# A change to a kernel

A Trainium2 kernel in Tile. Each change is traced through the code before it is run; then its result is given, and at the end why.

## The kernel

This version passes the check below.

~~~python
from contextlib import ExitStack
import concourse.bass as bass
import concourse.tile as tile
from concourse import mybir
from concourse.bass import ds, ts
from concourse.masks import make_identity, make_upper_triangular
from concourse._compat import with_exitstack
F32 = mybir.dt.float32
I32 = mybir.dt.int32
U32 = mybir.dt.uint32
AF = mybir.ActivationFunctionType
ALU = mybir.AluOpType
AX = mybir.AxisListType
P = 128
HEADS = 16
HD = 16
LN_EPS = 1e-5
DEN_EPS = 1e-6
@with_exitstack
def kernel_body(
    ctx: ExitStack,
    tc: tile.TileContext,
    x: bass.AP,
    wq: bass.AP,
    wk: bass.AP,
    wv: bass.AP,
    wo: bass.AP,
    bq: bass.AP,
    bk: bass.AP,
    bv: bass.AP,
    bo: bass.AP,
    rw: bass.AP,
    w1: bass.AP,
    b1: bass.AP,
    w2: bass.AP,
    b2: bass.AP,
    out: bass.AP,
):
    nc = tc.nc
    B, S, D = x.shape
    E, _, F = w1.shape
    TB = 512
    NT = TB // P
    NCC = D // P
    NFC = F // P
    NB = S // TB
    NG = 4
    HH = HEADS // 2
    W = 32
    ST = 256
    NS = ST // P
    ROUND_ENDS = (3, 4, 6, 8, 10, 12, 14, NB * B)
    ROUNDS = []
    for n in ROUND_ENDS:
        upto = max(0, -(-(2 * n * TB - E * (ST - 1)) // ST))
        if n == NB * B:
            upto = (2 * n * TB + E * (ST - 1)) // ST
        ROUNDS.append(upto - sum(ROUNDS))
    CAP = NB * B * TB + ST
    SPARE = E * CAP
    T = NB * B * TB
    R = D + 4
    const = ctx.enter_context(tc.tile_pool(name="const", bufs=1))
    wpool = ctx.enter_context(tc.tile_pool(name="weights", bufs=1))
    att = ctx.enter_context(tc.tile_pool(name="att", bufs=1))
    grp = ctx.enter_context(tc.tile_pool(name="grp", bufs=2))
    moe = ctx.enter_context(tc.tile_pool(name="moe", bufs=2))
    small = ctx.enter_context(tc.tile_pool(name="small", bufs=2))
    dram = ctx.enter_context(tc.tile_pool(name="dram", bufs=1, space=bass.MemoryType.DRAM))
    psum = ctx.enter_context(tc.tile_pool(name="psum", bufs=7, space=bass.MemoryType.PSUM))
    ps_s = ctx.enter_context(tc.tile_pool(name="ps_s", bufs=1, space=bass.MemoryType.PSUM))
    in_order = ctx.enter_context(ExitStack())
    in_order.enter_context(tc.manual_schedule(engines={mybir.EngineType.SP}))
    def bank(shape, name):
        return psum.tile(shape, F32, tag="ps", name=name)
    blocks = [(b, i * TB) for b in range(B) for i in range(NB)]
    def load_x(n: int):
        b, s0 = blocks[n]
        xt = att.tile([P, NT, D], F32, tag="x", bufs=4, name=f"x_{n}")
        step = P if n == 0 else TB
        for i in range(0, TB, step):
            (nc.sync if n == 0 and i // P % 2 == 0 else nc.scalar).dma_start(
                xt[:, i // P : (i + step) // P, :],
                x[b, s0 + i : s0 + i + step, :].rearrange("(t p) d -> p t d", p=P),
            )
        return xt
    xs = {0: load_x(0)}
    def load_square(w, name, queue, more=0):
        t = wpool.tile([P, NCC, D + more], F32, tag=name, name=name)
        queue.dma_start(t[:, :, 0:D], w.rearrange("(cc p) o -> p cc o", p=P))
        return t
    rw_sb = const.tile([P, NCC, E], F32, tag="rw", name="rw_sb")
    nc.scalar.dma_start(rw_sb, rw.rearrange("(cc p) e -> p cc e", p=P))
    wk_sb = load_square(wk, "wk_sb", nc.scalar)
    bk_sb = const.tile([P, NCC], F32, tag="bk", name="bk_sb")
    nc.sync.dma_start(bk_sb, bk)
    wq_sb = load_square(wq, "wq_sb", nc.sync)
    bq_sb = const.tile([P, NCC], F32, tag="bq", name="bq_sb")
    nc.sync.dma_start(bq_sb, bq)
    wv_sb = load_square(wv, "wv_sb", nc.sync, E)
    bv_bc = const.tile([P, D], F32, tag="bv", name="bv_bc")
    nc.sync.dma_start(bv_bc, bv.partition_broadcast(P))
    bo_bc = const.tile([P, D], F32, tag="bo", name="bo_bc")
    nc.sync.dma_start(bo_bc, bo.partition_broadcast(P))
    wo_sb = load_square(wo, "wo_sb", nc.sync, E)
    b1_sb = const.tile([P, E * NFC], F32, tag="b1", name="b1_sb")
    nc.sync.dma_start(b1_sb, b1)
    ident = const.tile([P, P], F32, tag="ident", name="ident")
    make_identity(nc, ident)
    neghalf = const.tile([P, NT], F32, tag="neghalf", name="neghalf")
    nc.vector.memset(neghalf, -0.5)
    def ins_of(i):
        return getattr(i, "ins", i)
    BEHIND = mybir.DependencyInfo(
        mybir.DependencyClass.NoSync, mybir.DependencyReason.SCHED_ONLY
    )
    def follow(inst, other):
        tc.add_manual_dep(
            ins_of(inst), ins_of(other).name, BEHIND, reason="order of issue"
        )
    QUIET = ROUND_ENDS[0] + 2
    def layernorm(src, dst, root_of=None, power=False, behind=None, first=False, last=None):
        st = small.tile([P, NT, 6], F32, tag="st", name="st")
        mv = small.tile([P, NT, 2], F32, tag="mv", name="mv")
        for t in range(NT):
            i = nc.vector.bn_stats(st[:, t, :], src[:, t, :])
            if behind:
                follow(i, behind[0])
            nc.vector.bn_aggr(mv[:, t, :], st[:, t, :])
        rstd = small.tile([P, NT], F32, tag="rstd", name="rstd")
        i = nc.vector.tensor_scalar_add(rstd, mv[:, :, 1], LN_EPS)
        if last is not None:
            follow(i, last)
        if power:
            root = small.tile([P, NT], F32, tag="root", name="root")
            nc.gpsimd.tensor_tensor(root, rstd, neghalf, ALU.pow)
        else:
            half = small.tile([P, NT], I32, tag="half", name="half")
            nc.vector.tensor_single_scalar(
                half, rstd.bitcast(I32), 1, op=ALU.logical_shift_right
            )
            guess = small.tile([P, NT], I32, tag="guess", name="guess")
            nc.vector.tensor_scalar(guess, half, -1.0, float(0x5F3759DF), ALU.mult, ALU.add)
            root = guess.bitcast(F32)
            error = small.tile([P, NT], F32, tag="error", name="error")
            for _ in range(3):
                nc.vector.scalar_tensor_tensor(error, root, -0.5, root, ALU.mult, ALU.mult)
                nc.vector.tensor_tensor(error, error, rstd, ALU.mult)
                nc.vector.scalar_tensor_tensor(root, error, 1.5, root, ALU.add, ALU.mult)
        if root_of is not None:
            nc.vector.tensor_tensor(root_of, rstd, root, ALU.mult)
        rstd = root
        shift = small.tile([P, NT], F32, tag="shift", name="shift")
        i = nc.vector.scalar_tensor_tensor(
            shift, mv[:, :, 0], -1.0, rstd, ALU.mult, ALU.mult
        )
        if behind is not None:
            behind[:] = [i]
        for t in range(NT):
            if t % 2 and not first:
                nc.scalar.activation(
                    dst[:, t, :], src[:, t, :], AF.Identity,
                    bias=shift[:, t : t + 1], scale=rstd[:, t : t + 1],
                )
                continue
            nc.vector.tensor_scalar(
                dst[:, t, :], src[:, t, :], mv[:, t, 0:1], rstd[:, t : t + 1],
                ALU.subtract, ALU.mult,
            )
        return rstd
    entered = {}
    turn = []
    def enter(n: int):
        xt = xs.pop(n)
        xn = att.tile([P, NT, D], F32, tag="xn", bufs=2, name=f"xn_{n}")
        std = small.tile([P, NT], F32, tag="std", bufs=3, name=f"std_{n}")
        layernorm(xt, xn, std, n <= QUIET, turn if n <= QUIET else None, n == 0)
        nc.gpsimd.tensor_tensor(
            xt, xt, bo_bc.unsqueeze(1).to_broadcast([P, NT, D]), ALU.add
        )
        entered[n] = xt, xn, std
    enter(0)
    causal = const.tile([P, P], F32, tag="causal", name="causal")
    make_upper_triangular(nc, causal)
    ones = const.tile([P, P], F32, tag="ones", name="ones")
    nc.vector.memset(ones, 1.0)
    before = const.tile([P, P], F32, tag="before", name="before")
    nc.vector.tensor_tensor(before, causal, ident, ALU.subtract)
    own = const.tile([P, HH, HD], F32, tag="own", name="own")
    nc.gpsimd.memset(own, 1.0)
    nc.gpsimd.affine_select(
        out=own, in_=own, compare_op=ALU.is_ge, fill=0.0, base=0,
        pattern=[[-HD, HH], [0, HD]], channel_multiplier=1,
    )
    nc.gpsimd.affine_select(
        out=own, in_=own, compare_op=ALU.is_ge, fill=0.0, base=HD - 1,
        pattern=[[HD, HH], [0, HD]], channel_multiplier=-1,
    )
    heads = const.tile([P, NCC, W], F32, tag="heads", name="heads")
    nc.vector.memset(heads, 0.0)
    for m in range(NCC):
        nc.vector.tensor_copy(heads[:, m, m * HH : (m + 1) * HH], own[:, :, 0])
    spread = const.tile([P, NCC, HH, HD], F32, tag="spread", name="spread")
    nc.gpsimd.memset(spread, 0.0)
    for t in range(NT):
        nc.gpsimd.affine_select(
            out=spread, in_=spread, compare_op=ALU.not_equal, fill=1.0, base=-W * t,
            pattern=[[-HH, NCC], [-1, HH], [0, HD]], channel_multiplier=1,
        )
    parity = const.tile([P, 2], F32, tag="parity", name="parity")
    for par in range(2):
        nc.vector.tensor_reduce(parity[:, par : par + 1], own[:, par::2, 0], AX.X, ALU.add)
    prio = const.tile([P, E], F32, tag="prio", name="prio")
    for e in range(E):
        nc.vector.memset(prio[:, e : e + 1], float(E - e))
    NK = max(max(ROUNDS), CAP // ST + 1) + 1
    count = const.tile([P, NK], F32, tag="count", name="count")
    nc.gpsimd.iota(
        count, pattern=[[1, NK]], base=0, channel_multiplier=0,
        allow_small_or_imprecise_dtypes=True,
    )
    vpads = []
    for i in range(2):
        vp = const.tile([P, NT, HH, 2 * W], F32, tag=f"vpad{i}", name=f"vpad_{i}")
        nc.gpsimd.memset(vp, 0.0)
        vpads.append(vp)
    state_ps = ps_s.tile([P, NCC, 2, HD], F32, tag="state", name="state_ps")
    rows = dram.tile([SPARE + CAP, R], F32, tag="rows", name="rows")
    out_rows = out.rearrange("b s d -> (b s) d")
    none = const.tile([P, NS, R], F32, tag="none", name="none")
    nc.gpsimd.memset(none, 0.0)
    nc.gpsimd.memset(none[:, :, D : D + 1], float(T))
    token = const.tile([P, NT], F32, tag="token", name="token")
    nc.gpsimd.iota(
        token, pattern=[[P, NT]], base=0, channel_multiplier=1,
        allow_small_or_imprecise_dtypes=True,
    )
    writes = []
    stored = []
    added = [[]]
    AFTER = mybir.DependencyInfo(mybir.DependencyClass.Sync, mybir.DependencyReason.DATA)
    def apart(inst, key):
        tc.declare_no_dep(inst, group=key, reason="disjoint rows")
        tc.add_to_no_dep_group(key, inst)
    def after(inst, others):
        for o in others:
            tc.add_manual_dep(inst, o.name, AFTER, reason="rows written before")
    cleared = []
    def clear_rows():
        first = rows.rearrange("(e c) d -> e c d", c=CAP)[:, 0:ST, :]
        i = ins_of(nc.sync.dma_start(
            first.rearrange("e (p a) d -> p e (a d)", a=NS),
            none.rearrange("p a d -> p (a d)").unsqueeze(1).to_broadcast([P, E + 1, NS * R]),
        ))
        apart(i, "none")
        cleared.append(i)
    def transposed(src, dst, name):
        for cc in range(NCC):
            pt = bank([P, NT, P], f"pt_{name}")
            for t in range(NT):
                nc.tensor.transpose(pt[:, t, :], src[:, t, ts(cc, P)], ident)
            nc.scalar.copy(dst[:, cc, :], pt.rearrange("p t i -> p (t i)"))
    def elu1(ps, bias, dst):
        ex = att.tile([P, TB], F32, tag="ex", bufs=2, name="ex")
        nc.scalar.activation(ex, ps, AF.Exp, bias=bias)
        nc.scalar.activation(dst, ps, AF.Relu, bias=bias)
        nc.vector.scalar_tensor_tensor(dst, ex, 1.0, dst, ALU.min, ALU.add)
    made = {}
    divided = [None]
    zlast = [None]
    def centre_router():
        ps = bank([P, E], "ps_mean")
        for cc in range(NCC):
            nc.tensor.matmul(
                ps, ones, rw_sb[:, cc, :], start=(cc == 0), stop=(cc == NCC - 1)
            )
        for cc in range(NCC):
            nc.vector.scalar_tensor_tensor(
                wv_sb[:, cc, D : D + E], ps, -1.0 / D, rw_sb[:, cc, :], ALU.mult, ALU.add
            )
    borw = const.tile([P, E], F32, tag="borw", name="borw")
    def apply_router():
        for src, name in ((wo_sb, "wo"), (bo_bc.unsqueeze(1), "bo")):
            N = NCC if name == "wo" else 1
            pt = bank([P, NCC, N, P], f"pt_{name}")
            for oc in range(NCC):
                for c in range(N):
                    nc.tensor.transpose(pt[:, oc, c, :], src[:, c, ts(oc, P)], ident)
            turn = att.tile([P, NCC, N, P], F32, tag="ex", bufs=2, name=f"turned_{name}")
            nc.scalar.copy(turn, pt)
            po = bank([P, N, E], f"po_{name}")
            for c in range(N):
                for oc in range(NCC):
                    nc.tensor.matmul(
                        po[:, c, :], turn[:, oc, c, :], wv_sb[:, oc, D : D + E],
                        start=(oc == 0), stop=(oc == NCC - 1),
                    )
            dst = wo_sb[:, :, D : D + E] if name == "wo" else borw.unsqueeze(1)
            nc.vector.tensor_copy(dst, po)
    def stage_a(n: int):
        b, s0 = blocks[n]
        if n not in entered:
            enter(n)
            yield
        xt, xn, std = entered.pop(n)
        if n + 1 < len(blocks):
            xs[n + 1] = load_x(n + 1)
        xnT = att.tile([P, NCC, TB], F32, tag="xnT", name=f"xnT_{n}")
        transposed(xn, xnT, "xn")
        if n == 0:
            centre_router()
        yield
        qT = att.tile([P, NCC, TB], F32, tag="qT", name=f"qT_{n}")
        kT = att.tile([P, NCC, TB], F32, tag="kT", bufs=2, name=f"kT_{n}")
        for w, bias, dst in ((wk_sb, bk_sb, kT), (wq_sb, bq_sb, qT)):
            for m in range(NCC):
                pp = bank([P, TB], "pp")
                for cc in range(NCC):
                    nc.tensor.matmul(
                        pp, w[:, cc, ts(m, P)], xnT[:, cc, :],
                        start=(cc == 0), stop=(cc == NCC - 1),
                    )
                elu1(pp, bias[:, m : m + 1], dst[:, m, :])
            yield
        z = att.tile([P, NCC, TB], F32, tag="z", name=f"z_{n}")
        carry = small.tile([P, NCC], F32, tag="carry", name=f"carry_{n}")
        for m in range(NCC):
            nc.vector.tensor_tensor_scan(
                z[:, m, :], kT[:, m, :], kT[:, m, :],
                0.0 if s0 == 0 else zlast[0][:, m : m + 1], ALU.add, ALU.bypass,
            )
        nc.vector.tensor_copy(carry, z[:, :, TB - 1])
        zlast[0] = carry
        i = nc.vector.tensor_tensor(z, z, qT, ALU.mult)
        if n > 0:
            turn[:] = [i]
        vp = vpads[n % 2]
        vp_v = vp.rearrange("p t q (s d) -> p t q s d", s=4)[:, :, :, 0::3, :]
        share = small.tile([P, NT, E], F32, tag="share", bufs=3, name=f"share_{n}")
        for t in range(NT):
            pv = bank([P, D + E], "pv")
            for cc in range(NCC):
                nc.tensor.matmul(
                    pv, xnT[:, cc, ts(t, P)], wv_sb[:, cc, :],
                    start=(cc == 0), stop=(cc == NCC - 1),
                )
            nc.vector.tensor_tensor(
                vp_v[:, t],
                pv[:, 0:D].rearrange("p (q s d) -> p q s d", s=2, d=HD),
                bv_bc.rearrange("p (q s d) -> p q s d", s=2, d=HD),
                ALU.add,
            )
            nc.scalar.activation(
                share[:, t, :], pv[:, D : D + E], AF.Copy, scale=std[:, t : t + 1]
            )
        yield
        k_tok = att.tile([P, NT, D], F32, tag="k_tok", bufs=2, name=f"k_tok_{n}")
        for t2 in range(NT // 2):
            pk = bank([P, 2, D], "pk")
            for j in range(2):
                for m in range(NCC):
                    nc.tensor.transpose(
                        pk[:, j, ts(m, P)], kT[:, m, ts(2 * t2 + j, P)], ident
                    )
            nc.scalar.copy(k_tok[:, 2 * t2 : 2 * t2 + 2, :], pk)
        if n < QUIET:
            enter(n + 1)
        yield
        pd = bank([P, P], "pd")
        for m in range(NCC):
            for t in range(NT):
                nc.tensor.matmul(
                    pd[W * t : W * t + W, :], heads[:, m, :], z[:, m, ts(t, P)],
                    start=(m == 0), stop=(m == NCC - 1), skip_group_check=True,
                    tile_position=(0, W * t),
                )
        rden = small.tile([P, P], F32, tag="rden", name="rden")
        nc.vector.tensor_scalar_add(rden, pd, DEN_EPS)
        nc.vector.reciprocal(rden, rden)
        yield
        yield
        qs = att.tile([P, NCC, TB], F32, tag="qs", bufs=2, name=f"qs_{n}")
        prs = [bank([P, NCC, P], f"pr_{t}") for t in range(NT)]
        for m in range(NCC):
            for t in range(NT):
                part = slice(W * t, W * t + W)
                nc.tensor.matmul(
                    prs[t][:, m, :], spread[part, m], rden[part, :], start=True, stop=True,
                    tile_position=(W * t, 0),
                )
        for t in range(NT):
            divided[0] = nc.vector.tensor_tensor(
                qs[:, :, ts(t, P)], qT[:, :, ts(t, P)], prs[t], ALU.mult
            )
        made[n] = (xt, kT, qs, k_tok, vp, vp_v, share)
        yield
    summed = {}
    sstate = [None]
    def stage_b(n: int):
        b, s0 = blocks[n]
        xt, kT, qs, k_tok, vp, vp_v, share = made.pop(n)
        vT = att.tile([P, NCC, TB], F32, tag="vT", bufs=2, name=f"vT_{n}")
        if s0 == 0:
            st = small.tile([P, NCC, NG, 2 * HD], F32, tag="S", bufs=2, name=f"S_{n}")
            nc.vector.memset(st, 0.0)
            sstate[0] = st
        def scores(c):
            qM = att.tile([P, NCC, 2, P], F32, tag="qM", bufs=2, name="qM")
            for par in range(2):
                nc.scalar.activation(
                    qM[:, :, par, :], qs[:, :, ts(c, P)], AF.Copy,
                    scale=parity[:, par : par + 1],
                )
            at = att.tile([P, NG, NCC, 2, P], F32, tag="at", bufs=2, name="at")
            sc = [bank([P, NCC, 2, P], f"sc_{g}") for g in range(NG)]
            for m in range(NCC):
                for g in range(NG):
                    part = slice(W * g, W * g + W)
                    nc.tensor.matmul(
                        sc[g][:, m, :, :], kT[part, m, ts(c, P)], qM[part, m, :, :],
                        start=True, stop=True,
                    )
            for g in range(NG):
                nc.vector.tensor_tensor(
                    at[:, g].rearrange("p m r i -> p (m r) i"),
                    sc[g].rearrange("p m r i -> p (m r) i"),
                    causal.unsqueeze(1).to_broadcast([P, NCC * 2, P]),
                    ALU.mult,
                )
            return at
        yield
        at = scores(0)
        yield
        for c in range(NT):
            nxt = scores(c + 1) if c + 1 < NT else None
            yield
            st = sstate[0]
            pn = bank([P, NCC, P], "pn")
            for m in range(NCC):
                nc.tensor.matmul(
                    pn[:, m, :], st[:, m].rearrange("p g d -> p (g d)"), qs[:, m, ts(c, P)],
                    start=(m == 0), stop=False, skip_group_check=True,
                )
            for m in range(NCC):
                for par in range(2):
                    for g in range(NG):
                        nc.tensor.matmul(
                            pn[W * g : W * g + W, m, :],
                            vp[:, c, NG * m + g, W * par : W * par + W],
                            at[:, g, m, par, :],
                            start=False, stop=(par == 1), skip_group_check=True,
                            tile_position=(0, W * g),
                        )
            nc.scalar.copy(vT[:, :, ts(c, P)], pn)
            if s0 + (c + 1) * P < S:
                for m in range(NCC):
                    for g in range(NG):
                        nc.tensor.matmul(
                            state_ps[W * g : W * g + W, m],
                            k_tok[:, c, P * m + W * g : P * m + W * g + W],
                            vp_v[:, c, NG * m + g],
                            start=(s0 == 0 and c == 0 and m == 0), stop=True,
                            skip_group_check=True, tile_position=(0, W * g),
                        )
                st = small.tile(
                    [P, NCC, NG, 2 * HD], F32, tag="S", bufs=2, name=f"S_{n}_{c}"
                )
                nc.vector.tensor_tensor(
                    st,
                    state_ps.rearrange("p m r d -> p m (r d)").unsqueeze(2).to_broadcast(
                        [P, NCC, NG, 2 * HD]
                    ),
                    own.rearrange("p (g r) d -> p g (r d)", r=2).unsqueeze(1).to_broadcast(
                        [P, NCC, NG, 2 * HD]
                    ),
                    ALU.mult,
                )
                sstate[0] = st
            at = nxt
            yield
        summed[n] = (xt, vT, share)
    bases = const.tile([P, E], F32, tag="base", name="bases")
    nc.vector.tensor_scalar_mul(bases, count[:, 0:E], float(CAP))
    ends = const.tile([P, E, 2 * NT + 1], F32, tag="ends", name="ends")
    nc.vector.tensor_copy(ends[:, :, 0], bases)
    taken = const.tile([P, E], F32, tag="taken", name="taken")
    nc.vector.memset(taken, 0.0)
    keepone = const.tile([P, E, 2 * NT + 1], F32, tag="keepone", name="keepone")
    nc.vector.memset(keepone, 1.0)
    nc.vector.memset(keepone[:, :, 0:1], 0.0)
    def stage_c(n: int):
        b, s0 = blocks[n]
        xt, vT, lg = summed.pop(n)
        if n == 0:
            apply_router()
        x1 = xt
        nc.vector.tensor_tensor(
            lg, lg, borw.unsqueeze(1).to_broadcast([P, NT, E]), ALU.add
        )
        for t in range(NT):
            px = bank([P, D + E], "px")
            for cc in range(NCC):
                nc.tensor.matmul(
                    px, vT[:, cc, ts(t, P)], wo_sb[:, cc, :],
                    start=(cc == 0), stop=(cc == NCC - 1),
                )
            nc.vector.tensor_tensor(x1[:, t, :], px[:, 0:D], xt[:, t, :], ALU.add)
            nc.vector.tensor_tensor(lg[:, t, :], px[:, D : D + E], lg[:, t, :], ALU.add)
        i = ins_of(nc.scalar.dma_start(
            out[b, s0 : s0 + TB, :].rearrange("(t p) d -> p t d", p=P), x1
        ))
        apart(i, "out")
        stored.append(i)
        yield
        sel = small.tile([P, NT, 2, E], F32, tag="sel", name="sel")
        def wide(v):
            return v.unsqueeze(2).to_broadcast([P, NT, E])
        prio_b = prio.unsqueeze(1).to_broadcast([P, NT, E])
        tops = []
        for r in range(2):
            top = small.tile([P, NT], F32, tag=f"top{r}", name="top")
            nc.vector.tensor_reduce(top, lg, AX.X, ALU.max)
            eq = small.tile([P, NT, E], F32, tag=f"eq{r}", name="eq")
            nc.vector.tensor_tensor(eq, lg, wide(top), ALU.is_equal)
            nc.vector.tensor_tensor(eq, eq, prio_b, ALU.mult)
            first = small.tile([P, NT], F32, tag=f"first{r}", name="first")
            nc.vector.tensor_reduce(first, eq, AX.X, ALU.max)
            selected = nc.vector.tensor_tensor(
                sel[:, :, r, :], eq, wide(first), ALU.is_equal
            )
            if r == 0:
                nc.vector.scalar_tensor_tensor(
                    lg, sel[:, :, 0, :], -3.0e38, lg, ALU.mult, ALU.add
                )
            tops.append(top)
        yield
        xn2 = att.tile([P, NT, R], F32, tag="xn2", bufs=3, name=f"xn2_{n}")
        rstd = layernorm(
            x1, xn2[:, :, 0:D], last=selected if n == len(blocks) - 1 else None
        )
        ed = small.tile([P, NT], F32, tag="ed", name="ed")
        nc.vector.tensor_tensor(ed, tops[0], tops[1], ALU.subtract)
        nc.vector.tensor_tensor(ed, ed, rstd, ALU.mult)
        nc.scalar.activation(xn2[:, :, D + 2], ed, AF.Tanh, scale=0.5)
        nc.vector.tensor_scalar(
            xn2[:, :, D + 1], xn2[:, :, D + 2], -0.5, 0.5, ALU.mult, ALU.add
        )
        nc.vector.tensor_scalar_add(xn2[:, :, D], token, float(n * TB))
        chosen = small.tile([P, NT, E], F32, tag="chosen", name="chosen")
        nc.vector.tensor_tensor(
            chosen, sel[:, :, 0, :],
            count[:, 0:E].unsqueeze(1).to_broadcast([P, NT, E]), ALU.mult,
        )
        nc.vector.tensor_reduce(xn2[:, :, D + 3], chosen, AX.X, ALU.add)
        yield
        sel_f = sel.rearrange("p t k e -> p (t k e)")
        M = 2 * NT
        pc = bank([P, 2, M, E], "pc")
        i = nc.tensor.matmul(
            pc[:, 0].rearrange("p m e -> p (m e)"), before, sel_f, start=True, stop=True
        )
        if n == len(blocks) - 1:
            follow(i, multiplied[0])
        nc.tensor.matmul(
            pc[:, 1].rearrange("p m e -> p (m e)"), ones, sel_f, start=True, stop=True
        )
        nc.vector.tensor_copy(
            ends[:, :, 1 : M + 1].rearrange("p e m -> p m e"), pc[:, 1]
        )
        upto = small.tile([P, E, M + 1], F32, tag="upto", name="upto")
        nc.vector.tensor_tensor_scan(
            upto.rearrange("p e m -> p (e m)"), keepone.rearrange("p e m -> p (e m)"),
            ends.rearrange("p e m -> p (e m)"), 0.0, ALU.mult, ALU.add,
        )
        at_slot = small.tile([P, M, E], F32, tag="at_slot", name="at_slot")
        nc.vector.tensor_tensor(
            at_slot, pc[:, 0], upto[:, :, 0:M].rearrange("p e m -> p m e"), ALU.add
        )
        nc.vector.tensor_tensor(
            at_slot, at_slot, sel.rearrange("p t k e -> p (t k) e"), ALU.mult
        )
        slot_f = small.tile([P, M], F32, tag="slot_f", name="slot_f")
        nc.vector.tensor_reduce(slot_f, at_slot, AX.X, ALU.add)
        slots = small.tile([P, M], U32, tag="slots", name="slots")
        nc.vector.tensor_copy(slots, slot_f)
        nc.vector.tensor_copy(ends[:, :, 0], upto[:, :, M])
        for k in range(2):
            for t in range(NT):
                s = ins_of(nc.gpsimd.indirect_dma_start(
                    out=rows[:, :],
                    out_offset=bass.IndirectOffsetOnAxis(
                        ap=slots[:, 2 * t + k : 2 * t + k + 1], axis=0
                    ),
                    in_=xn2[:, t, :], in_offset=None,
                ))
                apart(s, "rows")
                after(s, cleared)
                writes.append(s)
        yield
    holding = []
    def plan(r: int):
        N = ROUNDS[r]
        last = r == len(ROUNDS) - 1
        num = small.tile([P, E], F32, tag="num", name="num")
        i = nc.vector.tensor_tensor(num, ends[:, :, 0], bases, ALU.subtract)
        if not last:
            follow(i, divided[0])
        J = CAP // ST
        steps = small.tile([P, J], F32, tag="steps", name="steps")
        nc.vector.tensor_scalar(
            steps, count[:, 0:J], float(ST), 0.0 if last else float(ST - 1), ALU.mult, ALU.add
        )
        more = small.tile([P, E, J], F32, tag="more", bufs=1, name="more")
        nc.vector.tensor_tensor(
            more, num.unsqueeze(2).to_broadcast([P, E, J]),
            steps.unsqueeze(1).to_broadcast([P, E, J]), ALU.is_gt,
        )
        have = small.tile([P, E], F32, tag="have", name="have")
        nc.vector.tensor_reduce(have, more, AX.X, ALU.add)
        nc.vector.tensor_tensor(have, have, taken, ALU.subtract)
        cum = small.tile([P, E], F32, tag="cum", name="cum")
        nc.vector.tensor_tensor_scan(cum, have, have, 0.0, ALU.add, ALU.bypass)
        take = small.tile([P, E], F32, tag="take", name="take")
        nc.vector.tensor_tensor(take, have, cum, ALU.subtract)
        nc.vector.tensor_scalar(take, take, float(N), 0.0, ALU.add, ALU.max)
        nc.vector.tensor_tensor(take, take, have, ALU.min)
        nc.vector.tensor_tensor_scan(cum, take, take, 0.0, ALU.add, ALU.bypass)
        row0 = small.tile([P, E], F32, tag="row0", name="row0")
        nc.vector.tensor_tensor(row0, take, cum, ALU.subtract)
        nc.vector.tensor_tensor(row0, row0, taken, ALU.add)
        nc.vector.scalar_tensor_tensor(row0, row0, float(ST), bases, ALU.mult, ALU.add)
        nc.vector.tensor_tensor(taken, taken, take, ALU.add)
        cnt = count[:, 0:N]
        hot = small.tile([P, N, E], F32, tag="hot", bufs=1, name="hot")
        nc.vector.tensor_tensor(
            hot, cum.unsqueeze(1).to_broadcast([P, N, E]),
            cnt.unsqueeze(2).to_broadcast([P, N, E]), ALU.is_le,
        )
        te = grp.tile([P, N], F32, tag="te", name=f"te_{r}")
        nc.vector.tensor_reduce(te, hot, AX.X, ALU.add)
        nc.vector.tensor_scalar_min(te, te, float(E - 1))
        nc.vector.tensor_tensor(
            hot, te.unsqueeze(2).to_broadcast([P, N, E]),
            count[:, 0:E].unsqueeze(1).to_broadcast([P, N, E]), ALU.is_equal,
        )
        prod = small.tile([P, N, E], F32, tag="prod", bufs=1, name="prod")
        nc.vector.tensor_tensor(
            prod, hot, row0.unsqueeze(1).to_broadcast([P, N, E]), ALU.mult
        )
        off = small.tile([P, N], F32, tag="off", name="off")
        nc.vector.tensor_reduce(off, prod, AX.X, ALU.add)
        nc.vector.scalar_tensor_tensor(off, cnt, float(ST), off, ALU.mult, ALU.add)
        behind = None
        if last:
            nc.vector.tensor_scalar(num, num, -float(ST), 0.0, ALU.add, ALU.max)
            nc.vector.tensor_tensor(num, num, bases, ALU.add)
            nc.vector.tensor_tensor(
                prod, hot, num.unsqueeze(1).to_broadcast([P, N, E]), ALU.mult
            )
            final = small.tile([P, N], F32, tag="final", bufs=1, name="final")
            nc.vector.tensor_reduce(final, prod, AX.X, ALU.add)
            nc.vector.tensor_tensor(final, off, final, ALU.min)
            behind = grp.tile([P, N], F32, tag="behind", bufs=1, name="behind")
            nc.vector.tensor_tensor(behind, off, final, ALU.subtract)
            off = final
            full = small.tile([P, N], F32, tag="full", name="full")
            nc.vector.tensor_tensor(
                full, cum[:, E - 1 : E].to_broadcast([P, N]), cnt, ALU.is_gt
            )
            nc.vector.scalar_tensor_tensor(off, off, -float(SPARE), full, ALU.add, ALU.mult)
            nc.vector.tensor_scalar_add(off, off, float(SPARE))
        where = grp.tile([P, 2, N], I32, tag="where", name=f"where_{r}")
        nc.vector.tensor_copy(where[:, 0, :], te)
        nc.vector.tensor_copy(where[:, 1, :], off)
        b1t = grp.tile([P, N, NFC], F32, tag="b1t", name=f"b1t_{r}")
        b1_v = b1_sb.rearrange("p (e f) -> p f e", f=NFC)
        for f in range(NFC):
            nc.vector.tensor_tensor(
                prod, hot, b1_v[:, f, :].unsqueeze(1).to_broadcast([P, N, E]), ALU.mult
            )
            nc.vector.tensor_reduce(b1t[:, :, f], prod, AX.X, ALU.add)
        if last:
            held = grp.tile([P, 1], I32, tag="held", bufs=1, name="held")
            nc.vector.tensor_copy(held, cum[:, E - 1 : E])
            holding.append(held)
        return where, te, b1t, behind
    plans = {}
    multiplied = [None]
    def slot_tiles(todo):
        state = {}
        def fetch_rows(j):
            r, k = todo[j]
            if r not in plans:
                plans[r] = plan(r)
            where, te, b1t, behind = plans[r]
            e = nc.sync.value_load(where[0:1, 0, k : k + 1], min_val=0, max_val=E - 1)
            row = nc.sync.value_load(
                where[0:1, 1, k : k + 1], min_val=0, max_val=SPARE
            )
            xs_t = moe.tile([P, NS, R], F32, tag="xs", bufs=3, name=f"xs_{r}_{k}")
            i = ins_of(nc.sync.dma_start(
                xs_t, rows[ds(row, ST), :].rearrange("(a p) d -> p a d", p=P)
            ))
            tc.add_to_no_dep_group("rows", i)
            after(i, writes[: 2 * NT * ROUND_ENDS[r]] + cleared)
            state[j] = {
                "e": e, "xs": xs_t, "bias": b1t[:, k, :], "te": te[:, k : k + 1],
                "behind": None if behind is None else behind[:, k : k + 1],
            }
        def fetch_in(j):
            w1t = moe.tile([P, NCC, F], F32, tag="w1", bufs=3, name=f"w1_{j}")
            nc.sync.dma_start(
                w1t, w1[ds(state[j]["e"], 1), :, :].rearrange("o (cc p) f -> p (o cc) f", p=P)
            )
            state[j]["w1"] = w1t
        def fetch_out(j):
            e = state[j]["e"]
            w2t = moe.tile([P, NFC, D], F32, tag="w2", bufs=3, name=f"w2_{j}")
            nc.sync.dma_start(
                w2t, w2[ds(e, 1), :, :].rearrange("o (fc p) d -> p (o fc) d", p=P)
            )
            b2t = moe.tile([P, D], F32, tag="b2", bufs=3, name=f"b2_{j}")
            nc.sync.dma_start(b2t, b2[ds(e, 1), :].to_broadcast([P, D]))
            state[j]["w2"], state[j]["b2"] = w2t, b2t
        def turned(j):
            xs_t = state[j]["xs"]
            xT = moe.tile([P, NCC, ST], F32, tag="xT", name="xT")
            pt = bank([P, NCC, NS, P], "pt_xs")
            for cc in range(NCC):
                for a in range(NS):
                    nc.tensor.transpose(pt[:, cc, a, :], xs_t[:, a, ts(cc, P)], ident)
            copied = nc.vector.tensor_copy(
                xT.rearrange("p c s -> p (c s)"), pt.rearrange("p c a s -> p (c a s)")
            )
            state[j]["xs"] = xT
            to = moe.tile([P, NS], U32, tag="to", bufs=10, name=f"to_{j}")
            follow(nc.vector.tensor_copy(to, xs_t[:, :, D]), copied)
            wt = moe.tile([P, NS], F32, tag="wt", bufs=6, name=f"wt_{j}")
            follow(nc.vector.scalar_tensor_tensor(
                wt, xs_t[:, :, D + 3], state[j]["te"], xs_t[:, :, D + 2],
                ALU.is_equal, ALU.mult,
            ), copied)
            nc.vector.tensor_tensor(wt, wt, xs_t[:, :, D + 1], ALU.add)
            if state[j]["behind"] is not None:
                nc.vector.scalar_tensor_tensor(
                    wt, token[:, 0:NS], state[j]["behind"], wt, ALU.is_ge, ALU.mult
                )
            state[j]["to"], state[j]["wt"] = to, wt
        def hidden(j):
            xT, w1t, bias = (state[j][key] for key in ("xs", "w1", "bias"))
            hT = moe.tile([P, NFC, ST], F32, tag="hT", name="hT")
            for f2 in range(NFC // 2):
                ph = bank([P, 2, ST], "ph")
                for i in range(2):
                    f = 2 * f2 + i
                    for cc in range(NCC):
                        multiplied[0] = nc.tensor.matmul(
                            ph[:, i, :], w1t[:, cc, ts(f, P)], xT[:, cc, :],
                            start=(cc == 0), stop=(cc == NCC - 1),
                        )
                for i in range(2):
                    f = 2 * f2 + i
                    nc.scalar.activation(
                        hT[:, f, :], ph[:, i, :], AF.Gelu, bias=bias[:, f : f + 1]
                    )
            state[j]["hT"] = hT
        def output(j, behind_rows):
            mine = state.pop(j)
            w2t, b2t, hT, to, wt = (mine[key] for key in ("w2", "b2", "hT", "to", "wt"))
            py = bank([P, NS, D], "py")
            for a in range(NS):
                for f in range(NFC):
                    multiplied[0] = nc.tensor.matmul(
                        py[:, a, :], hT[:, f, ts(a, P)], w2t[:, f, :],
                        start=(f == 0), stop=(f == NFC - 1),
                    )
            yt = moe.tile([P, NS, D], F32, tag="y", bufs=4, name=f"y_{j}")
            nc.vector.tensor_tensor(
                yt, py, b2t.unsqueeze(1).to_broadcast([P, NS, D]), ALU.add
            )
            for a in range(NS):
                nc.vector.tensor_scalar_mul(yt[:, a, :], yt[:, a, :], wt[:, a : a + 1])
            def store():
                mine = []
                finished = len(writes) == 2 * NT * len(blocks) and behind_rows
                for a in range(NS):
                    i = ins_of(nc.gpsimd.indirect_dma_start(
                        out=out_rows, in_=yt[:, a, :], in_offset=None, compute_op=ALU.add,
                        bounds_check=T - 1, oob_is_err=False,
                        out_offset=bass.IndirectOffsetOnAxis(ap=to[:, a : a + 1], axis=0),
                    ))
                    if finished:
                        tc.add_manual_dep(i, writes[-1].name, BEHIND, reason="order of issue")
                    apart(i, f"out{len(added)}")
                    tc.add_to_no_dep_group("out", i)
                    after(i, added[-1] + stored)
                    mine.append(i)
                added.append(mine)
            return store
        J = len(todo)
        LEAD = 3
        for j in range(min(LEAD, J)):
            fetch_rows(j)
            if j < LEAD - 1:
                fetch_in(j)
        fetch_out(0)
        yield
        turned(0)
        if J > 1:
            yield
        wait = []
        for j in range(J + 1):
            if j < J:
                hidden(j)
            if j + 1 < J:
                turned(j + 1)
            if j + LEAD - 1 < J:
                fetch_in(j + LEAD - 1)
            if j < J:
                yield
            if j > 0:
                wait.append(output(j - 1, len(writes) == 2 * NT * len(blocks)))
            while len(wait) > (j < J):
                wait.pop(0)()
            if j + 1 < J:
                fetch_out(j + 1)
            if j + LEAD < J:
                fetch_rows(j + LEAD)
            if j < J:
                yield
    begins = {n - 1: r for r, n in enumerate(ROUND_ENDS)}
    HOLD = 2
    class Work:
        def __init__(self, todo):
            self.todo = todo
            self.it = slot_tiles(todo)
            self.steps = 0
        def step(self, n=1):
            for _ in range(n):
                if next(self.it, "end") == "end":
                    return False
                self.steps += 1
            return True
    LIKELY = 2 * NB * B * TB // ST + E // 2
    todo = [(r, k) for r, c in enumerate(ROUNDS) for k in range(c)]
    work = Work(todo[:LIKELY])
    open_tiles = 0
    NBLK = len(blocks)
    clear_rows()
    for s in range(NBLK + 2):
        gens = []
        if s < NBLK:
            gens.append(stage_a(s))
        if 0 <= s - 1 < NBLK:
            gens.append(stage_b(s - 1))
        if s - 2 >= 0:
            gens.append(stage_c(s - 2))
        limit = 2 * (open_tiles - 3)
        left = max(0, limit - work.steps)
        upto = min([n + 2 for n in begins if n + 2 >= s])
        if s == NBLK + 1:
            left = max(0, left - 2 * HOLD)
        share = -(-left // (upto - s + 1))
        ran = 0
        order = (22, 13, 5)[(s > NBLK - 1) + (s > NBLK)]
        i = 0
        while gens:
            for it in list(gens):
                if next(it, "end") == "end":
                    gens.remove(it)
                i += 1
                if s == NBLK + 1 and i == 2:
                    work.step()
                while s <= NBLK and ran < share and ran * order < i * share:
                    work.step()
                    ran += 1
        while ran < share:
            work.step()
            ran += 1
        if s - 2 in begins:
            open_tiles += ROUNDS[begins[s - 2]]
    while work.step():
        pass
    held = nc.values_load(holding[0][0:1, 0:1], min_val=0, max_val=ROUNDS[-1])
    in_order.close()
    with ExitStack() as within:
        for tile_ in todo[LIKELY:]:
            within.enter_context(tc.If(held > tile_[1]))
            for _ in slot_tiles([tile_]):
                pass
_OUTS = [((4, 2048, 256), 'float32')]
def kernel(**inputs):
    import numpy as _np
    import concourse.bacc as _bacc
    import concourse.tile as _tile
    from concourse import mybir as _mybir
    from concourse.bass_utils import run_bass_kernel_spmd as _run
    g = {k: _np.asarray(v) for k, v in inputs.items()}
    host = {
        'x': g['L0_attn_x'],
        'wq': g['L0_attn_Wq'],
        'wk': g['L0_attn_Wk'],
        'wv': g['L0_attn_Wv'],
        'wo': g['L0_attn_Wo'],
        'bq': g['L0_attn_bq'].reshape(-1, 128).T,
        'bk': g['L0_attn_bk'].reshape(-1, 128).T,
        'bv': g['L0_attn_bv'],
        'bo': g['L0_attn_bo'],
        'rw': g['L0_ffn_router_w'].T,
        'w1': g['L0_ffn_w1'].transpose(0, 2, 1),
        'b1': g['L0_ffn_b1'].reshape(-1, 128).T,
        'w2': g['L0_ffn_w2'].transpose(0, 2, 1),
        'b2': g['L0_ffn_b2'],
    }
    nc = _bacc.Bacc("TRN2", target_bir_lowering=False, num_devices=1)
    arrays, args = {}, []
    for name, a in host.items():
        a = _np.ascontiguousarray(a)
        arrays[f"in_{name}_dram"] = a
        args.append(nc.dram_tensor(f"in_{name}_dram", a.shape, _mybir.dt.from_np(a.dtype), kind="ExternalInput").ap())
    for i, (shape, dtype) in enumerate(_OUTS):
        dt = _mybir.dt.from_np(_np.dtype(dtype))
        args.append(nc.dram_tensor(f"out_{i}_dram", shape, dt, kind="ExternalOutput").ap())
    with _tile.TileContext(nc) as tc:
        kernel_body(tc, *args)
    r = _run(nc, [arrays], core_ids=[0])
    got = tuple(r.results[0][f"out_{i}_dram"] for i in range(len(_OUTS)))
    return got[0]
~~~

## The check

Each version is built for the chip and then run in the instruction-level simulator with its race detector on. The run must end, and the outputs must be finite and agree with the reference within bounds. A version can fail by a data race, a semaphore race, a deadlock, NaN or inf, wrong values, a read of memory that it has not written, or a refusal by the build. The simulator fills memory that was never written with NaN and refuses most reads of bytes that still belong to an earlier tile. Tile gives a tile its slot at its first write; tiles of one tag take their slots in the order in which the code first writes them, while other ready work may be reordered; a deadlock over slots is found when the kernel is built.

## Change 1, to the kernel above

~~~diff
--- before.py
+++ after.py
@@ -111,15 +111,15 @@
     nc.vector.memset(neghalf, -0.5)
     def ins_of(i):
         return getattr(i, "ins", i)
-    BEHIND = mybir.DependencyInfo(
-        mybir.DependencyClass.NoSync, mybir.DependencyReason.SCHED_ONLY
-    )
     def follow(inst, other):
         tc.add_manual_dep(
-            ins_of(inst), ins_of(other).name, BEHIND, reason="order of issue"
+            ins_of(inst), ins_of(other).name,
+            mybir.DependencyInfo(
+                mybir.DependencyClass.NoSync, mybir.DependencyReason.SCHED_ONLY
+            ), reason="order of issue",
         )
     QUIET = ROUND_ENDS[0] + 2
-    def layernorm(src, dst, root_of=None, power=False, behind=None, first=False, last=None):
+    def layernorm(src, dst, root_of=None, power=False, behind=None, first=False):
         st = small.tile([P, NT, 6], F32, tag="st", name="st")
         mv = small.tile([P, NT, 2], F32, tag="mv", name="mv")
         for t in range(NT):
@@ -128,9 +128,7 @@
                 follow(i, behind[0])
             nc.vector.bn_aggr(mv[:, t, :], st[:, t, :])
         rstd = small.tile([P, NT], F32, tag="rstd", name="rstd")
-        i = nc.vector.tensor_scalar_add(rstd, mv[:, :, 1], LN_EPS)
-        if last is not None:
-            follow(i, last)
+        nc.vector.tensor_scalar_add(rstd, mv[:, :, 1], LN_EPS)
         if power:
             root = small.tile([P, NT], F32, tag="root", name="root")
             nc.gpsimd.tensor_tensor(root, rstd, neghalf, ALU.pow)
@@ -525,9 +523,7 @@
             nc.vector.tensor_tensor(eq, eq, prio_b, ALU.mult)
             first = small.tile([P, NT], F32, tag=f"first{r}", name="first")
             nc.vector.tensor_reduce(first, eq, AX.X, ALU.max)
-            selected = nc.vector.tensor_tensor(
-                sel[:, :, r, :], eq, wide(first), ALU.is_equal
-            )
+            nc.vector.tensor_tensor(sel[:, :, r, :], eq, wide(first), ALU.is_equal)
             if r == 0:
                 nc.vector.scalar_tensor_tensor(
                     lg, sel[:, :, 0, :], -3.0e38, lg, ALU.mult, ALU.add
@@ -535,9 +531,7 @@
             tops.append(top)
         yield
         xn2 = att.tile([P, NT, R], F32, tag="xn2", bufs=3, name=f"xn2_{n}")
-        rstd = layernorm(
-            x1, xn2[:, :, 0:D], last=selected if n == len(blocks) - 1 else None
-        )
+        rstd = layernorm(x1, xn2[:, :, 0:D])
         ed = small.tile([P, NT], F32, tag="ed", name="ed")
         nc.vector.tensor_tensor(ed, tops[0], tops[1], ALU.subtract)
         nc.vector.tensor_tensor(ed, ed, rstd, ALU.mult)
@@ -556,11 +550,9 @@
         sel_f = sel.rearrange("p t k e -> p (t k e)")
         M = 2 * NT
         pc = bank([P, 2, M, E], "pc")
-        i = nc.tensor.matmul(
+        nc.tensor.matmul(
             pc[:, 0].rearrange("p m e -> p (m e)"), before, sel_f, start=True, stop=True
         )
-        if n == len(blocks) - 1:
-            follow(i, multiplied[0])
         nc.tensor.matmul(
             pc[:, 1].rearrange("p m e -> p (m e)"), ones, sel_f, start=True, stop=True
         )
@@ -685,7 +677,7 @@
             holding.append(held)
         return where, te, b1t, behind
     plans = {}
-    multiplied = [None]
+    ahead = [3]
     def slot_tiles(todo):
         state = {}
         def fetch_rows(j):
@@ -697,12 +689,12 @@
             row = nc.sync.value_load(
                 where[0:1, 1, k : k + 1], min_val=0, max_val=SPARE
             )
-            xs_t = moe.tile([P, NS, R], F32, tag="xs", bufs=3, name=f"xs_{r}_{k}")
+            xs_t = moe.tile([P, NS, R], F32, tag="xs", bufs=5, name=f"xs_{r}_{k}")
             i = ins_of(nc.sync.dma_start(
                 xs_t, rows[ds(row, ST), :].rearrange("(a p) d -> p a d", p=P)
             ))
             tc.add_to_no_dep_group("rows", i)
-            after(i, writes[: 2 * NT * ROUND_ENDS[r]] + cleared)
+            after(i, writes + cleared)
             state[j] = {
                 "e": e, "xs": xs_t, "bias": b1t[:, k, :], "te": te[:, k : k + 1],
                 "behind": None if behind is None else behind[:, k : k + 1],
@@ -754,7 +746,7 @@
                 for i in range(2):
                     f = 2 * f2 + i
                     for cc in range(NCC):
-                        multiplied[0] = nc.tensor.matmul(
+                        nc.tensor.matmul(
                             ph[:, i, :], w1t[:, cc, ts(f, P)], xT[:, cc, :],
                             start=(cc == 0), stop=(cc == NCC - 1),
                         )
@@ -764,13 +756,13 @@
                         hT[:, f, :], ph[:, i, :], AF.Gelu, bias=bias[:, f : f + 1]
                     )
             state[j]["hT"] = hT
-        def output(j, behind_rows):
+        def output(j):
             mine = state.pop(j)
             w2t, b2t, hT, to, wt = (mine[key] for key in ("w2", "b2", "hT", "to", "wt"))
             py = bank([P, NS, D], "py")
             for a in range(NS):
                 for f in range(NFC):
-                    multiplied[0] = nc.tensor.matmul(
+                    nc.tensor.matmul(
                         py[:, a, :], hT[:, f, ts(a, P)], w2t[:, f, :],
                         start=(f == 0), stop=(f == NFC - 1),
                     )
@@ -782,15 +774,12 @@
                 nc.vector.tensor_scalar_mul(yt[:, a, :], yt[:, a, :], wt[:, a : a + 1])
             def store():
                 mine = []
-                finished = len(writes) == 2 * NT * len(blocks) and behind_rows
                 for a in range(NS):
                     i = ins_of(nc.gpsimd.indirect_dma_start(
                         out=out_rows, in_=yt[:, a, :], in_offset=None, compute_op=ALU.add,
                         bounds_check=T - 1, oob_is_err=False,
                         out_offset=bass.IndirectOffsetOnAxis(ap=to[:, a : a + 1], axis=0),
                     ))
-                    if finished:
-                        tc.add_manual_dep(i, writes[-1].name, BEHIND, reason="order of issue")
                     apart(i, f"out{len(added)}")
                     tc.add_to_no_dep_group("out", i)
                     after(i, added[-1] + stored)
@@ -803,6 +792,7 @@
             fetch_rows(j)
             if j < LEAD - 1:
                 fetch_in(j)
+        loaded = LEAD
         fetch_out(0)
         yield
         turned(0)
@@ -819,17 +809,18 @@
             if j < J:
                 yield
             if j > 0:
-                wait.append(output(j - 1, len(writes) == 2 * NT * len(blocks)))
+                wait.append(output(j - 1))
             while len(wait) > (j < J):
                 wait.pop(0)()
             if j + 1 < J:
                 fetch_out(j + 1)
-            if j + LEAD < J:
-                fetch_rows(j + LEAD)
+            while loaded <= j + ahead[0] and loaded < J:
+                fetch_rows(loaded)
+                loaded += 1
             if j < J:
                 yield
     begins = {n - 1: r for r, n in enumerate(ROUND_ENDS)}
-    HOLD = 2
+    HOLD = 5
     class Work:
         def __init__(self, todo):
             self.todo = todo
@@ -860,6 +851,7 @@
         upto = min([n + 2 for n in begins if n + 2 >= s])
         if s == NBLK + 1:
             left = max(0, left - 2 * HOLD)
+            ahead[0] = 5
         share = -(-left // (upto - s + 1))
         ran = 0
         order = (22, 13, 5)[(s > NBLK - 1) + (s > NBLK)]
@@ -869,9 +861,7 @@
                 if next(it, "end") == "end":
                     gens.remove(it)
                 i += 1
-                if s == NBLK + 1 and i == 2:
-                    work.step()
-                while s <= NBLK and ran < share and ran * order < i * share:
+                while ran < share and ran * order < i * share:
                     work.step()
                     ran += 1
         while ran < share:
~~~

### Trace

1. The hunks in order.
 - `BEHIND` is inlined into `follow`.
 - `layernorm` loses `last` and one `follow`.
 - `stage_c` loses `selected`, the `last=` argument, and the `follow` of the first `pc` matmul.
 - `multiplied` becomes `ahead = [3]`.
 - Tag `xs` goes from `bufs=3` to `bufs=5`.
 - The row load waits on `writes + cleared` in place of a slice of `writes`.
 - `hidden` and `output` stop recording matmuls, and `output` loses `behind_rows`.
 - `store` loses its manual edge to `writes[-1]`.
 - A counter `loaded` drives `fetch_rows(loaded)`.
 - `HOLD` goes from 2 to 5, and `ahead[0] = 5` is set at `s == NBLK + 1`.
 - The `i == 2` step and the `s <= NBLK` guard go.

2. Names. Does any use of a removed name remain? `BEHIND` was used in `follow` and in `store`; the first is inlined, the second removed. `multiplied` was read only in `stage_c` and set in `hidden` and `output`, all edited. `selected`, `last` and `behind_rows` go together with their call sites. In `layernorm`, the later `i = nc.vector.scalar_tensor_tensor(` still sets `i` before `behind[:] = [i]`. No name dangles.

3. Removed edges. Did any of them carry data? Each was `DependencyClass.NoSync` with `SCHED_ONLY`, so it carried no semaphore. `sel` before `before, sel_f`, `mv` before `rstd`, and `yt`/`to` before the scatter are tile accesses that Tile tracks by itself. The scatter-add to `out_rows` keeps `after(i, added[-1] + stored)`, which is Sync. The dropped edge to `writes[-1]` only placed Pool instructions; row writes go to `rows`, adds to `out_rows`, so they share no destination.

4. Row-load waits. Does `writes + cleared` miss a write that the slice had? There are 16 blocks, each appending `2*NT = 8` writes. For the last round the slice was `writes[:128]`, which is all of them. For an earlier round, a plan made once `ROUND_ENDS[r]` blocks have been traced sees at least that prefix, so the new list contains the old one. The list holds only instructions traced earlier, so the edges point backwards. Later scatters write slots above the counts that `plan` saw, hence other rows. This direction can cost time, not order.

5. Plan timing. Can `ahead` make `plan(r)` run before its blocks are counted? E is not printed; 8 is taken as an example. `ROUNDS` is then 5, 4, 8, 8, 8, 8, 8, 22: 49 before the last round, 71 in all, with `LIKELY` 68. Work step 1 loads rows 0 to 2, step 2 turns tile 0, step 4+2j ends the second half of j. With `ahead` 3 at j=0, `loaded` is 3, `3 <= 3` holds once, so row 3 is loaded, as `j + LEAD` did. At j=1 row 4 follows. While `ahead` is 3 the limit `2*(open_tiles-3)` makes the last j equal `open_tiles-5`, whose load is `open_tiles-2`, an open tile.

6. The end, by numbers. At s=15, `open_tiles` is 41, the limit 76 and `upto` 15, so steps reach 76. Round 6 then opens 49. At s=16 the limit is 92, `upto` is 17, left 16 and share 8, so steps reach 84 (j=40, `loaded` 44). At s=17, left is 8, and `max(0, 8 - 10)` gives 0: no work step runs beside `stage_c(15)`. In general the cap of `2*open_tiles-16` gives at most j = `open_tiles-10` and row `open_tiles-5` with `ahead` 5, so a different E keeps this closed as well. The guard's removal therefore exposes no unplanned round.

7. The drain. Step 86 is j=41: `loaded <= 46` loads 44, 45 and 46. j=42 loads 47, j=43 loads 48, and j=44 loads 49, which calls `plan(7)`. By then all 128 writes and the final `ends[:, :, 0]` copy are traced, so counts and rows are complete. `holding[0]` is filled before `values_load`, since 49 is below 68.

8. The `xs` slots. Does row 46 overwrite a tile still being read? It takes tile 41's slot of five. `turned(41)` was traced at j=40 and is the only reader: transposes, `to`, `wt`. In general j+5 reuses j, and `turned(j)` and `turned(j+1)` precede that load. Tile orders the reuse by those readers; their inputs never need the later load, so SP in program order does not close a cycle. `to` and `wt` are separate tiles with unchanged counts.

9. Plan tiles. `te`, `where` and `b1t` have two slots. `plan(7)` at j=44 takes round 5's slot; round 5's tiles are 33 to 40, whose `hidden` and `turned` are all traced earlier. Round 6's stays. `behind` and `held` are allocated once.

10. One-tile calls under `tc.If`. J is 1: row 0 is loaded, `loaded = LEAD` is 3, and `loaded < J` is false. `output(j - 1)` runs at j=1. The waits equal the earlier 128 writes.

11. SBUF space. `xs` is 2*260*4 = 2080 bytes, so growth is 4160. D is 256; F is not printed. With E=8 and F=512, rounding small tiles to 32 bytes: const 25568, weights 8320, att 106688, grp 1408. moe: xs 10400, w1 12288, w2 12288, b2 3072, xT 4096, hT 8192, y 8192, to and wt 512, together 59040. small is about 10656. The sum is 211680 against 208 KiB = 212992, which the Trainium skill's SBUF page gives as about what is usable. It fits narrowly on these values; since F and E are not printed, this remains the residual doubt. PSUM is untouched.

12. Cross-engine waits. Could SP, holding at row 44 for block 15's scatters, starve those scatters? They need `xn2` and `slots`, made from `stage_c(15)`, whose loads are traced earlier on SP or the scalar queue. PSUM banks for `pc` are first written before those of tile 41's `ph` in code order. No circle forms: every edge points to earlier code, and Pool's order is drawn with the Sync edges present.

13. Weighing. The riskiest new access is the row load five ahead, covering both a possible early plan and slot reuse. `left = max(0, left - 2 * HOLD)` with `HOLD = 5` closes the first, and `bufs=5` with `turned(j + 1)` before the loads closes the second. The removed edges ordered issue only. The narrow space sum is the remaining risk; a pass is expected.

Verdict before the run: it passes the check (chance of passing: 88 in 100).

### Result

The version passed the check.

## Why change 1 passed

A near version failed with a data race:

~~~text
RaceCondition: Single-core race (core 0)
READ(rows_189) without proper synchronization with prior op WRITE(rows_189) that updates DMASW2_49 to 80, but this READ only waited on DMASW2_49 >= 64. Both are SDMA packets (numbered per (queue, engine) ring, over the whole run, in the order their producers registered them): prior is packet #34 on SWDGE queue 0 (qPoolDynamic) engine 1; current is packets on HWDGE queue of SP (qSPDynamicHW) engines 0,1,2,3,4,5,6,7,8,9,10,11,12,13,14,15 (#33 on engine 0): different DMA queues, and nothing but a waited semaphore orders packets across queues. Remedy: wait the earlier DMA's semaphore before issuin [cut]
[cut]
~~~

From that version to this one (the hunks that bear on the fault; 15 others are left out):

~~~diff
--- before.py
+++ after.py
@@ -595,5 +587,4 @@
                 ))
                 apart(s, "rows")
-                tc.add_to_no_dep_group(f"rows{n}", s)
                 after(s, cleared)
                 writes.append(s)
@@ -699,12 +690,10 @@
                 where[0:1, 1, k : k + 1], min_val=0, max_val=SPARE
             )
-            xs_t = moe.tile([P, NS, R], F32, tag="xs", bufs=3, name=f"xs_{r}_{k}")
+            xs_t = moe.tile([P, NS, R], F32, tag="xs", bufs=5, name=f"xs_{r}_{k}")
             i = ins_of(nc.sync.dma_start(
                 xs_t, rows[ds(row, ST), :].rearrange("(a p) d -> p a d", p=P)
             ))
             tc.add_to_no_dep_group("rows", i)
-            for later in range(ROUND_ENDS[r], NB * B):
-                tc.declare_no_dep(i, group=f"rows{later}", reason="rows not yet counted")
-            after(i, writes[: 2 * NT * ROUND_ENDS[r]] + cleared)
+            after(i, writes + cleared)
             state[j] = {
                 "e": e, "xs": xs_t, "bias": b1t[:, k, :], "te": te[:, k : k + 1],
~~~

The easiest place to break is the load of `xs_t` from `rows` after scatters that it does not await. `plans[r] = plan(r)` is lazy: it reads `ends` as traced at the first load of round r, which can be after more blocks than `ROUND_ENDS[r]`. Tiles it picks may then hold rows of those extra blocks.

The near version awaited only `writes[: 2 * NT * ROUND_ENDS[r]] + cleared` and, with `tc.declare_no_dep(i, group=f"rows{later}", ...)`, told Tile to drop the load's dependency on later blocks. Its message fits: the READ waited for 64, the WRITE raised the semaphore to 80, one scatter further. Likely this is round 1: four blocks give 32 scatters, four on each of eight software-DMA semaphores, 64. The message does not name block or round.

This version has no such declaration and awaits `writes + cleared`, every scatter traced so far. The kernel before the change had the short slice too; there the load made no `declare_no_dep` of its own, so Tile's tracking of `rows` likely added the missing waits.

The deciding rule is in the message and the Trainium skill's DMA page: only a waited completion semaphore orders DMAs on different queues.

On a chip. No chip run of this version is shown, and a pass in the simulator leaves that open.

The trace in hindsight. The forecast was right. Step 4 decided it: it saw that the new list contains the old slice, holds only instructions traced before the load, and that later scatters write other rows. It did not ask whether the slice alone was enough, nor that a late `plan(r)` can count blocks beyond `ROUND_ENDS[r]`, nor that the load likely keeps Tile's own dependency. The counts of steps 5 to 9 and the pool sums of step 11 that were recounted agree; its `small` figure was left approximate. The numbers of steps 5 to 9, 11 and 12 rest on a guessed E of 8, and step 11 also on F of 512, neither printed. The pass settles that the build found space and no deadlock over slots.

To carry over. When a change edits the waits of a DMA read that follows indirect writes, compare the awaited list with the writes already counted when its address was planned, and check whether a no-dependency declaration removes the tracking that covers the rest.
